# A change to a kernel

A Trainium2 kernel in Tile for eight cores. Each change is traced through the code before it is run; then its result is given, and at the end why.

## The inputs

From the reference program:

~~~python
kernel_name = 'mk_recurrent_d1_jaxref_r8_1856e0'
~~~

The reference program's inputs, by name, type and shape, before any split over the cores:

~~~text
L0_attn_x: bfloat16 [2, 1024, 512]
L0_attn_w_qkv: bfloat16 [1536, 512]
L0_attn_b_qkv: bfloat16 [1536]
L0_attn_w_out: bfloat16 [512, 512]
L0_attn_b_out: bfloat16 [512]
L0_ffn_w_gate: bfloat16 [8, 170, 64]
L0_ffn_w_up: bfloat16 [8, 170, 64]
L0_ffn_w_down: bfloat16 [8, 64, 170]
~~~

## The kernel

This version passes the check below.

~~~python
import numpy as np
import ml_dtypes
import concourse.bass as bass
import concourse.tile as tile
from concourse import replica_groups as rg
from concourse import mybir
from concourse.masks import make_identity
BF = mybir.dt.bfloat16
F32 = mybir.dt.float32
AF = mybir.ActivationFunctionType
ALU = mybir.AluOpType
AX = mybir.AxisListType
def input_shard_spec():
    return {"L0_attn_x": ("core_a", None, None)}
def _oct_struct():
    triples = [(1, 2, 3), (1, 4, 5), (1, 7, 6), (2, 4, 6), (2, 5, 7), (3, 4, 7), (3, 6, 5)]
    s = np.zeros((8, 8, 8), np.int64)
    s[0, 0, 0] = 1
    for i in range(1, 8):
        s[0, i, i] = 1
        s[i, 0, i] = 1
        s[i, i, 0] = -1
    for a, b, c in triples:
        for x, y, z in ((a, b, c), (b, c, a), (c, a, b)):
            s[x, y, z] = 1
            s[y, x, z] = -1
    return s
OCT = _oct_struct()
def _sign(i, k):
    return int(OCT[i ^ k, i, k])
def _tables():
    bf = ml_dtypes.bfloat16
    pos = np.arange(1024, dtype=np.float64)
    kal = np.zeros((4, 5, 4, 2, 1024), np.float32)
    qal = np.zeros((4, 5, 4, 2, 1024), np.float32)
    for r in range(4):
        for g in range(2):
            for j in range(4):
                v = (2.0 ** (-(8 * r + 2 * j + g + 1) / 4.0)) * pos
                a1 = v.astype(bf).astype(np.float64)
                a2 = (v - a1).astype(bf).astype(np.float64)
                a3 = (v - a1 - a2).astype(bf).astype(np.float64)
                kal[r, 0, j, g] = 1.0
                kal[r, 1, j, g] = a1
                kal[r, 2, j, g] = a2
                kal[r, 3, j, g] = a3
                kal[r, 4, j, g] = 1.0
                qal[r, 1:4, j, g] = 1.0
                qal[r, 4, j, g] = -v
    signs = np.zeros((128, 4), np.float32)
    for v, (s0, s1) in enumerate(((1, 1), (1, -1), (-1, 1), (-1, -1))):
        signs[:64, v] = s0
        signs[64:, v] = s1
    mk = np.zeros((128, 640), np.float32)
    for p in range(128):
        mk[p, 385 + p : 512] = -1e30
        mk[p, 512 : 512 + p] = -1e30
    return kal.astype(bf), qal.astype(bf), signs, mk.astype(bf)
VAR = {(1, 1): 0, (1, -1): 1, (-1, 1): 2, (-1, -1): 3}
def kernel(tc, ins, outs):
    nc = tc.nc
    x = ins["L0_attn_x"]
    wqkv = ins["L0_attn_w_qkv"]
    bqkv = ins["L0_attn_b_qkv"]
    wout = ins["L0_attn_w_out"]
    bout = ins["L0_attn_b_out"]
    wg, wu, wd = ins["L0_ffn_w_gate"], ins["L0_ffn_w_up"], ins["L0_ffn_w_down"]
    out = outs[0]
    kal_np, qal_np, signs_np, mk_np = _tables()
    t_kal = nc.inline_tensor(kal_np, name="t_kal")
    t_qal = nc.inline_tensor(qal_np, name="t_qal")
    t_signs = nc.inline_tensor(signs_np, name="t_signs")
    t_mk = nc.inline_tensor(mk_np, name="t_mk")
    groups = [list(range(8))]
    with (
        tc.sbuf_pool(name="const", bufs=1) as cp,
        tc.sbuf_pool(name="work", bufs=2) as wp,
        tc.sbuf_pool(name="pexp", bufs=12) as pp,
        tc.psum_pool(name="ps_s", bufs=5) as ps_s,
        tc.psum_pool(name="ps_o", bufs=1) as ps_o,
        tc.psum_pool(name="ps_m", bufs=2) as ps_m,
    ):
        pid = nc.sync.partition_id()
        r4 = pid % 4
        xt = cp.tile([128, 8, 512], BF, name="xt")
        xv = x[0].rearrange("(t p) d -> p t d", p=128)
        nc.sync.dma_start(out=xt[:, 0:2], in_=xv[:, 0:2])
        nc.scalar.dma_start(out=xt[:, 2:4], in_=xv[:, 2:4])
        nc.sync.dma_start(out=xt[:, 4:6], in_=xv[:, 4:6])
        nc.scalar.dma_start(out=xt[:, 6:8], in_=xv[:, 6:8])
        wq3 = cp.tile([128, 3, 512], BF, name="wq3")
        nc.sync.dma_start(
            out=wq3[:], in_=wqkv.rearrange("(k r) c -> r k c", k=3)[bass.ds(r4 * 128, 128)]
        )
        b3 = cp.tile([128, 3, 1], BF, name="b3")
        nc.sync.dma_start(
            out=b3[:], in_=bqkv.rearrange("(k r o) -> r k o", k=3, o=1)[bass.ds(r4 * 128, 128)]
        )
        mk = cp.tile([128, 640], BF, name="mk")
        nc.sync.dma_start(out=mk[:], in_=t_mk[:])
        ident = cp.tile([128, 128], BF, name="ident")
        eps = cp.tile([128, 1], F32, name="eps")
        nc.gpsimd.memset(eps[:], 1e-5)
        mhalf = cp.tile([128, 4], F32, name="mhalf")
        nc.gpsimd.memset(mhalf[:], -0.5)
        warm = cp.tile([128, 1], F32, name="warm")
        nc.scalar.activation(warm[:], eps[:], AF.Exp)
        make_identity(nc, ident[:])
        kaug = cp.tile([128, 2, 1024], BF, name="kaug")
        nc.gpsimd.memset(kaug[:].rearrange("p g q -> p (g q)").bitcast(F32), 0.0)
        qp = cp.tile([128, 2, 4, 1024], BF, name="qp")
        zeros = cp.tile([128, 512], BF, name="zeros")
        nc.vector.memset(zeros[:].bitcast(F32), 0.0)
        nc.vector.memset(qp[:, 0].rearrange("p j q -> p (j q)").bitcast(F32), 0.0)
        nc.gpsimd.memset(qp[:, 1].rearrange("p j q -> p (j q)").bitcast(F32), 0.0)
        wgu = cp.tile([85, 2, 2, 8, 64], BF, name="wgu")
        for m, w in enumerate((wg, wu)):
            for h in range(2):
                nc.sync.dma_start(out=wgu[:, m, h], in_=w.rearrange("j (h p) d -> h p j d", h=2)[h])
        wdn = cp.tile([128, 4, 170], BF, name="wdn")
        nc.sync.dma_start(out=wdn[:], in_=wd.rearrange("(t j) d o -> (j d) t o", j=2))
        nc.sync.dma_start(
            out=kaug[0:20], in_=t_kal[bass.ds(r4, 1)].rearrange("o r j g q -> (o r j) g q")
        )
        for j in range(4):
            nc.sync.dma_start(
                out=qp[j : 17 + j : 4, :, j],
                in_=t_qal[bass.ds(r4, 1)].rearrange("o r j g q -> (o r) j g q")[:, j],
            )
        signs = cp.tile([128, 4], F32, name="signs")
        nc.sync.dma_start(out=signs[:], in_=t_signs[:])
        ones_f = cp.tile([128, 128], F32, name="ones_f")
        nc.gpsimd.memset(ones_f[:], 1.0)
        ones_r = cp.tile([128, 128], BF, name="ones_r")
        nc.gpsimd.memset(ones_r[:], 0.0)
        nc.gpsimd.memset(ones_r[0:1, :], 1.0)
        mt = cp.tile([128, 8, 2, 128], BF, name="mt")
        vv = cp.tile([128, 8, 8, 18], BF, name="vv")
        nc.gpsimd.memset(vv[:, :, :, 16:18], 1.0)
        bias = cp.tile([128, 4], F32, name="bias")
        def st_tile(shape, dt):
            return ps_s.tile(shape, dt, name="st", tag="s")
        def s_tile(shape, dt):
            return ps_s.tile(shape, dt, name="s", tag="s")
        def m_tile(shape, dt):
            return ps_m.tile(shape, dt, name="m", tag="m")
        rr = [0]
        def h_tile(shape, dt):
            rr[0] ^= 1
            return (s_tile if rr[0] else st_tile)(shape, dt)
        mv = cp.tile([128, 8, 2], F32, name="mv")
        rstd = cp.tile([128, 8], F32, name="rstd")
        nmr = cp.tile([128, 8], F32, name="nmr")
        xn = cp.tile([128, 8, 512], BF, name="xn")
        xnT = cp.tile([128, 4, 1024], BF, name="xnT")
        xoT = cp.tile([128, 4, 4, 256], BF, name="xoT")
        def ln_stats(ts):
            for t in ts:
                st6 = wp.tile([128, 6], F32, name="st6", tag="st6", bufs=4)
                nc.vector.bn_stats(out=st6[:], in_=xt[:, t])
                nc.vector.bn_aggr(out=mv[:, t], in_=st6[:])
        def ln_rstd(a, b):
            ve = wp.tile([128, b - a], F32, name="ve", tag="ve")
            nc.vector.tensor_scalar(ve[:], mv[:, a:b, 1], 1e-5, None, op0=ALU.add)
            nc.gpsimd.tensor_tensor(rstd[:, a:b], ve[:], mhalf[:, 0 : b - a], op=ALU.pow)
        def ln_norm(a, b):
            nc.vector.scalar_tensor_tensor(
                out=nmr[:, a:b], in0=mv[:, a:b, 0], scalar=-1.0, in1=rstd[:, a:b], op0=ALU.mult, op1=ALU.mult
            )
            for t in range(a, b):
                nc.vector.tensor_scalar(
                    xn[:, t], xt[:, t], rstd[:, t : t + 1], nmr[:, t : t + 1], op0=ALU.mult, op1=ALU.add
                )
        busy = ps_o.tile([128, 512], F32, name="busy", tag="ops")
        def keep_warm(n):
            for _ in range(n):
                nc.tensor.matmul(busy[:], zeros[:, 0:128], zeros[:], start=True, stop=True)
        def xT(t):
            if t == 6:
                ps = ps_o.tile([128, 2, 4, 128], BF, name="busy2", tag="ops")
            else:
                ps = s_tile([128, 2, 4, 128], BF)
            for u in range(2):
                for c in range(4):
                    nc.tensor.transpose(ps[:, u, c], xn[:, t + u, 128 * c : 128 * c + 128], ident[:])
            return ps
        wqkT = cp.tile([128, 2, 4, 128], BF, name="wqkT")
        wvT = cp.tile([128, 4, 128], BF, name="wvT")
        perm = ident[:].rearrange("p (j g d) -> p g d j", j=4, g=2)
        permc = cp.tile([128, 128], BF, name="permc")
        def weight_turns():
            for kind in (0, 1):
                ps = h_tile([128, 4, 128], F32)
                for c in range(4):
                    nc.tensor.matmul(
                        ps[:, c].rearrange("p (g d j) -> p g d j", g=2, j=4), wq3[:, kind, 128 * c : 128 * c + 128], perm,
                        start=True, stop=True,
                    )
                nc.scalar.copy(wqkT[:, kind], ps[:])
        def bias_turn():
            ps = h_tile([128, 2], F32)
            nc.tensor.matmul(ps[:], permc[:], b3[:, 0:2].rearrange("p k o -> p (k o)"), start=True, stop=True)
            nc.scalar.copy(bias[:, 0:2], ps[:])
            nc.scalar.mul(bias[:, 3:4], ps[:, 0:1], 0.25)
            nc.gpsimd.tensor_copy(bias[:, 2:3], b3[:, 2])
        def value_turn():
            ps = h_tile([128, 4, 128], BF)
            for c in range(4):
                nc.tensor.transpose(ps[:, c], wq3[:, 2, 128 * c : 128 * c + 128], ident[:])
            nc.scalar.copy(wvT[:], ps[:])
        qd = [cp.tile([128, 1024], BF, name=f"qd{g}") for g in range(2)]
        def o_tile(shape, dt):
            return ps_o.tile(shape, dt, name="early", tag="ops")
        def proj_k(hf):
            cs = slice(512 * hf, 512 * hf + 512)
            ps = (m_tile if hf else h_tile)([128, 512], F32)
            for c in range(4):
                nc.tensor.matmul(ps[:], wqkT[:, 1, c], xnT[:, c, cs], start=(c == 0), stop=(c == 3))
            for g in range(2):
                gs = slice(64 * g, 64 * g + 64)
                if g == 0 or hf == 1:
                    nc.scalar.activation(kaug[64:128, g, cs], ps[gs], AF.Identity, bias=bias[gs, 1:2])
                else:
                    nc.vector.tensor_scalar(kaug[64:128, g, cs], ps[gs], bias[gs, 1:2], None, op0=ALU.add)
        def proj_q(hf):
            cs = slice(512 * hf, 512 * hf + 512)
            ps = (o_tile if hf else h_tile)([128, 512], F32)
            for c in range(4):
                nc.tensor.matmul(ps[:], wqkT[:, 0, c], xnT[:, c, cs], start=(c == 0), stop=(c == 3))
            for g in range(2):
                gs = slice(64 * g, 64 * g + 64)
                if g == 0 or hf == 1:
                    nc.scalar.activation(qd[g][64:128, cs], ps[gs], AF.Identity, bias=bias[gs, 3:4], scale=0.25)
                else:
                    nc.vector.tensor_scalar(
                        qd[g][64:128, cs], ps[gs], bias[gs, 0:1], 0.25, op0=ALU.add, op1=ALU.mult
                    )
            if hf == 0:
                spread_q(0)
        def spread_q(hf):
            cs = slice(512 * hf, 512 * hf + 512)
            for g in range(2):
                for j in range(4):
                    eng = (nc.sync, nc.gpsimd)[j % 2]
                    eng.dma_start(out=qp[64 + j : 128 : 4, g, j, cs], in_=qd[g][64 + j : 128 : 4, cs])
        def proj_v(hf):
            ps = (o_tile if hf else h_tile)([128, 4, 128], F32)
            for u in range(4):
                t = 4 * hf + u
                for c in range(4):
                    nc.tensor.matmul(
                        ps[:, u], xnT[:, c, 128 * t : 128 * t + 128], wvT[:, c], start=(c == 0), stop=(c == 3)
                    )
            nc.scalar.copy(
                vv[:, 4 * hf : 4 * hf + 4, :, 0:16], ps[:].rearrange("p u (h d) -> p u h d", h=8)
            )
        def turn(t, eng):
            ps = xT(t)
            eng(xnT[:, :, 128 * t : 128 * t + 256].rearrange("p c (u q) -> p u c q", u=2), ps[:])
        def own_dma(hf):
            if hf == 0:
                nc.sync.dma_start(out=xoT[:, :, 0, 0:128], in_=xnT[:, :, bass.ds(r4 * 128, 128)])
                return
            for i in range(2):
                nc.sync.dma_start(
                    out=xoT[:, :, 0, 128 + 64 * i : 192 + 64 * i], in_=xnT[:, :, bass.ds(768 - 256 * i + r4 * 64, 64)]
                )
        sums = cp.tile([128, 3], F32, name="sums")
        nc.gpsimd.memset(sums[:], 0.0)
        junk = cp.tile([128, 1024], BF, name="junk")
        mean = cp.tile([128, 3], F32, name="mean")
        thr = cp.tile([128, 3], F32, name="thr")
        inv = cp.tile([128, 3], F32, name="inv")
        off = cp.tile([128, 1], F32, name="off")
        nc.gpsimd.memset(off[:], -192.0)
        shift = cp.tile([128, 1], F32, name="shift")
        nc.gpsimd.memset(shift[:], 192.0)
        prod = cp.tile([128, 2], F32, name="prod")
        zhalf = prod[:, 1:2]
        tgu = cp.tile([85, 2, 2, 512], BF, name="tgu")
        wgu_f = wgu[:].rearrange("p m h j d -> p m h (j d)")
        tdn = cp.tile([128, 4, 192], BF, name="tdn")
        nc.gpsimd.memset(tdn[:, :, 170:192], 192.0)
        tT = cp.tile([128, 4, 2, 2, 170], BF, name="tT")
        aM = cp.tile([128, 4, 512], BF, name="aM")
        aR = cp.tile([128, 4, 512], BF, name="aR")
        woT = cp.tile([128, 4, 512], BF, name="woT")
        def absum(m):
            if m < 2:
                nc.scalar.activation(
                    junk[0:85], wgu[:, m].rearrange("p h j d -> p (h j d)"), AF.Abs, accum_out=sums[0:85, m : m + 1]
                )
                return
            nc.scalar.activation(
                junk[:, 0:680], wdn[:].rearrange("p t o -> p (t o)"), AF.Abs, accum_out=sums[:, 2:3]
            )
        def scales():
            ps = m_tile([128, 3], F32)
            nc.tensor.matmul(ps[:], ones_f[:], sums[:], start=True, stop=True)
            nc.vector.tensor_scalar(mean[:], ps[:], 1.0 / 87040.0, None, op0=ALU.mult)
            nc.vector.tensor_scalar(thr[:], mean[:], 0.5, None, op0=ALU.mult)
            nc.vector.reciprocal(inv[:], mean[:])
            nc.vector.tensor_mul(prod[:, 0:1], mean[:, 0:1], mean[:, 1:2])
            nc.vector.scalar_tensor_tensor(
                out=prod[:, 1:2], in0=prod[:, 0:1], scalar=0.25, in1=mean[:, 2:3], op0=ALU.mult, op1=ALU.mult
            )
        def variants(tt):
            ts = slice(128 * tt, 128 * tt + 128)
            for v in range(1, 4):
                nc.gpsimd.tensor_scalar(
                    xoT[:, :, v, ts], xoT[:, :, 0, ts], signs[:, v : v + 1], 1.0, op0=ALU.mult, op1=ALU.mult
                )
        def prep_gu(m):
            ps = m_tile([128, 4, 2, 86], BF)
            for jp in range(4):
                for h in range(2):
                    nc.tensor.transpose(
                        ps[:, jp, h, 0:85], tgu[:, m, h, 128 * jp : 128 * jp + 128], ident[0:85, 0:85]
                    )
            nc.scalar.activation(
                tT[:, :, 0, m].rearrange("p j (h o) -> p j h o", h=2), ps[:, :, :, 0:85], AF.Identity, bias=off[:]
            )
            nc.sync.dma_start(out=tT[0:64, :, 1, m], in_=tT[64:128, :, 0, m])
            nc.sync.dma_start(out=tT[64:128, :, 1, m], in_=tT[0:64, :, 0, m])
        def prep_wo(c2):
            ps = m_tile([128, 2, 4, 128], BF)
            for u in range(2):
                c = 2 * c2 + u
                for t in range(4):
                    nc.tensor.transpose(ps[:, u, t], wo[:, t, 128 * c : 128 * c + 128], ident[:])
            nc.scalar.copy(woT[:, 2 * c2 : 2 * c2 + 2], ps[:].rearrange("p u t c -> p u (t c)"))
        def prep_dn():
            ps = m_tile([128, 4, 128], BF)
            pr = m_tile([128, 4, 2, 64], F32)
            for t in range(4):
                nc.tensor.transpose(ps[:, t], tdn[:, t, 0:128], ident[:])
            for t in range(4):
                for b in range(2):
                    for u in range(2):
                        jj = b ^ u
                        nc.tensor.matmul(
                            pr[64 * b : 64 * b + 64, t, u], tdn[:, t, 128:192], ident[:, 64 * jj : 64 * jj + 64],
                            start=True, stop=True, skip_group_check=True,
                        )
            psf = ps[:].rearrange("p t c -> p (t c)")
            nc.scalar.activation(aM[:, 0], psf, AF.Identity, bias=off[:])
            nc.scalar.activation(aR[:, 0], pr[:].rearrange("p t u d -> p (t u d)"), AF.Identity, bias=off[:])
            nc.gpsimd.tensor_scalar(aM[:, 1], aM[:, 0], -1.0, 1.0, op0=ALU.mult, op1=ALU.mult)
            nc.gpsimd.tensor_copy(aM[:, 2:4], aM[:, 0:2])
            for v in range(1, 4):
                nc.gpsimd.tensor_scalar(aR[:, v], aR[:, 0], signs[:, v : v + 1], 1.0, op0=ALU.mult, op1=ALU.mult)
        engs = {mybir.EngineType.PE, mybir.EngineType.Activation, mybir.EngineType.DVE}
        manual = tc.manual_schedule(engines=engs)
        manual.__enter__()
        tb4 = nc.tensor.partition_id() // 4 * 4
        nc.gpsimd.tensor_copy(permc[:].rearrange("p (g d j) -> p g d j", g=2, j=4), perm)
        ln_stats([0, 1])
        ln_rstd(0, 2)
        ln_stats([2, 3])
        ln_rstd(2, 4)
        nc.gpsimd.memset(mt[:].rearrange("p t g c -> p (t g c)").bitcast(F32), 0.0)
        ln_norm(0, 2)
        ln_norm(2, 4)
        ln_stats([4])
        keep_warm(14)
        weight_turns()
        turn(0, nc.scalar.copy)
        turn(2, nc.vector.tensor_copy)
        bias_turn()
        ln_stats([5])
        value_turn()
        absum(0)
        keep_warm(3)
        ln_stats([6])
        wo = cp.tile([128, 4, 512], BF, name="wo")
        nc.sync.dma_start(out=wo[:], in_=wout.rearrange("(t p) c -> p t c", p=128))
        xo = cp.tile([128, 2, 512], BF, name="xo")
        nc.sync.dma_start(out=xo[:, 0], in_=x[0, bass.ds(r4 * 128, 128), :])
        for i in range(2):
            nc.sync.dma_start(out=xo[64 * i : 64 * i + 64, 1], in_=x[0, bass.ds(768 - 256 * i + r4 * 64, 64), :])
        bo = cp.tile([128, 512], BF, name="bo")
        nc.gpsimd.memset(bo[:].bitcast(F32), 0.0)
        nc.sync.dma_start(out=bo[0:1, :], in_=bout.rearrange("(o c) -> o c", o=1))
        proj_q(0)
        proj_k(0)
        ln_stats([7])
        ln_rstd(4, 8)
        own_dma(0)
        variants(0)
        proj_v(0)
        absum(2)
        prep_wo(0)
        keep_warm(2)
        absum(1)
        gout = cp.tile([128, 2, 512], F32, name="gout")
        hbs = [cp.tile([128, 8, 128], BF, name=f"hb{t}") for t in range(2)]
        hrs = [cp.tile([128, 4, 2, 64], BF, name=f"hr{t}") for t in range(2)]
        hTs = [cp.tile([128, 12, 128], BF, name=f"hT{t}") for t in range(2)]
        for t in range(2):
            nc.gpsimd.memset(hrs[t][:, :, :, 42:64], 0.0)
        def hparts(tt, k):
            return (hbs[tt][:, k], slice(0, 128)), (hrs[tt][:, k // 2, k % 2, 0:42], slice(128, 170))
        def gate(tt, k):
            ps = m_tile([128, 2, 170], F32)
            for c in range(4):
                J = (2 * c) ^ k
                v = VAR[(_sign(2 * c, k), _sign(2 * c + 1, k))]
                nc.tensor.matmul(
                    ps[:], xoT[:, c, v, 128 * tt : 128 * tt + 128], tT[:, J // 2, J % 2],
                    start=(c == 0), stop=(c == 3),
                )
            th = wp.tile([128, 170], F32, name="th", tag="th", bufs=4)
            nc.scalar.activation(th[:], ps[:, 0], AF.Tanh, scale=thr[:, 0:1])
            if tt == 1 and k >= 7:
                pr = wp.tile([128, 170], F32, name="pr", tag="pr")
                nc.vector.scalar_tensor_tensor(
                    out=pr[:], in0=th[:], scalar=1.0, in1=ps[:, 0], op0=ALU.add, op1=ALU.mult
                )
                for dst, cs in hparts(tt, k):
                    nc.vector.tensor_mul(dst, pr[:, cs], ps[:, 1, cs])
                return
            gu = wp.tile([128, 2, 170], F32, name="gu", tag="gu", bufs=4)
            nc.scalar.copy(gu[:], ps[:])
            pr = wp.tile([128, 170], F32, name="pr", tag="pr")
            nc.gpsimd.tensor_mul(pr[:], gu[:, 0], gu[:, 1])
            pt_ = wp.tile([128, 170], F32, name="pt_", tag="pt_")
            nc.gpsimd.tensor_mul(pt_[:], pr[:], th[:])
            for dst, cs in hparts(tt, k):
                nc.gpsimd.tensor_add(dst, pt_[:, cs], pr[:, cs])
        def hturn(tt, q):
            ps = m_tile([128, 6, 128], BF)
            for u in range(6):
                n = 6 * q + u
                src = hbs[tt][:, n] if n < 8 else hrs[tt][:, n - 8].rearrange("p a o -> p (a o)")
                nc.tensor.transpose(ps[:, u], src, ident[:])
            (nc.vector.tensor_copy if tt else nc.scalar.copy)(hTs[tt][:, 6 * q : 6 * q + 6], ps[:])
        def down(tt, kk):
            ps = m_tile([128, 128], F32)
            out2 = ps[:].rearrange("p (a d) -> p a d", a=2)
            mm = []
            for n in range(12):
                blocks = []
                for k in (2 * kk, 2 * kk + 1):
                    if n < 8:
                        blocks.append((n ^ k) + (0 if _sign(n, k) > 0 else 8))
                    else:
                        i = 2 * (n - 8)
                        blocks.append((i ^ k) + 8 * VAR[(_sign(i, k), _sign(i + 1, k))])
                src = (aM if n < 8 else aR)[:].rearrange("p s (j d) -> p (s j) d", d=64)
                b0, b1 = blocks
                if n < 8 and b1 < b0:
                    b1 += 16
                if b1 > b0:
                    mm.append((out2, n, src[:, b0 : b1 + 1 : b1 - b0]))
                else:
                    mm.append((out2[:, 0], n, src[:, b0]))
                    mm.append((out2[:, 1], n, src[:, b1]))
            for x, (dst, n, rhs) in enumerate(mm):
                nc.tensor.matmul(
                    dst, hTs[tt][:, n], rhs, start=(x == 0), stop=(x == len(mm) - 1), skip_group_check=True
                )
            tz = wp.tile([128, 128], F32, name="tz", tag="tz")
            nc.scalar.activation(tz[:], ps[:], AF.Tanh, scale=zhalf)
            nc.vector.scalar_tensor_tensor(
                out=gout[:, tt, 128 * kk : 128 * kk + 128], in0=tz[:], scalar=1.0, in1=ps[:], op0=ALU.add, op1=ALU.mult
            )
        def tern_shift(m):
            if m == 0:
                nc.scalar.activation(tgu[:, m], wgu_f[:, m], AF.Identity, scale=inv[0:85, m : m + 1], bias=shift[0:85])
            else:
                nc.gpsimd.tensor_scalar(tgu[:, m], wgu_f[:, m], inv[0:85, m : m + 1], 192.0, op0=ALU.mult, op1=ALU.add)
        def tern_clip(m):
            nc.vector.tensor_scalar(tgu[:, m], tgu[:, m], 193.0, 191.0, op0=ALU.min, op1=ALU.max)
        def dn_shift():
            nc.gpsimd.tensor_scalar(tdn[:, :, 0:170], wdn[:], inv[:, 2:3], 192.0, op0=ALU.mult, op1=ALU.add)
        def dn_clip():
            nc.vector.tensor_scalar(tdn[:, :, 0:170], tdn[:, :, 0:170], 193.0, 191.0, op0=ALU.min, op1=ALU.max)
        def ffn_pieces():
            P = [(prep_gu, 0), (prep_gu, 1), (prep_dn,)] + [(gate, 0, k) for k in range(8)]
            P += [(gate, 1, 0), None, (gate, 1, 1), (hturn, 0, 0), (gate, 1, 2), (hturn, 0, 1)]
            P += [(down, 0, k) for k in range(4)]
            P += [(gate, 1, k) for k in range(3, 8)] + [None, (hturn, 1, 0), (hturn, 1, 1)]
            P += [(down, 1, k) for k in range(4)]
            return P
        XW = (128, 128, 64)
        osend = [cp.tile([128, 8, w], BF, name=f"osend{h}") for h, w in enumerate(XW)]
        orecv = [cp.tile([128, 8, w], BF, name=f"orecv{h}") for h, w in enumerate(XW)]
        nc.gpsimd.memset(osend[1][:, :, 0:64], 0.0)
        def s_banks(c):
            if c == 0:
                return [[(0, 0, 128, 0), (1, 0, 256, 128)]]
            if c == 1:
                return [[(0, 0, 384, 0)], [(1, 0, 512, 0)]]
            if c == 2:
                return [[(0, 0, 512, 0)], [(1, 0, 512, 0)], [(0, 512, 128, 0), (1, 512, 256, 128)]]
            return [[(0, 0, 512, 0)], [(1, 0, 512, 0)], [(0, 512, 384, 0)], [(1, 512, 512, 0)]]
        pms = {}
        def s_bank(c, g, segs, j):
            ps = s_tile([128, 512], F32)
            for i, (u, lo, n, off) in enumerate(segs):
                q0 = 128 * (2 * c + u)
                nc.tensor.matmul(
                    ps[:, off : off + n], qp[:, g, j, q0 : q0 + 128], kaug[:, g, lo : lo + n], start=(i == 0),
                    stop=True, skip_group_check=True,
                )
            for u, lo, n, off in segs:
                if c < 2:
                    if (c, g) not in pms:
                        pms[c, g] = wp.tile([128, 2, 4], F32, name="pm1", tag="pm1")
                    dst = pms[c, g][:, u, j : j + 1]
                else:
                    if (c, g) not in pms:
                        pms[c, g] = wp.tile([128, 2, 4, 2], F32, name="pm", tag="pm")
                    dst = pms[c, g][:, u, j, lo // 512 : lo // 512 + 1]
                if lo + n == 128 * (2 * c + u) + 128:
                    mj = wp.tile([128, 512], BF, name="mj", tag="mj")
                    nc.vector.tensor_tensor_reduce(
                        out=mj[:, 0:n], in0=ps[:, off : off + n], in1=mk[:, 512 - n : 512], scale=1.0, scalar=-3e38,
                        op0=ALU.add, op1=ALU.max, accum_out=dst,
                    )
                else:
                    nc.vector.tensor_reduce(out=dst, in_=ps[:, off : off + n], axis=AX.X, op=ALU.max)
        def max_combine(c, g):
            if c >= 2:
                nc.vector.tensor_reduce(
                    out=mt[:, 2 * c : 2 * c + 2, g, 0:4],
                    in_=pms[c, g][:], axis=AX.X, op=ALU.max, negate=True,
                )
            else:
                nc.vector.tensor_scalar(mt[:, 2 * c : 2 * c + 2, g, 0:4], pms[c, g][:], -1.0, None, op0=ALU.mult)
        def max_post(c, g, eng2=nc.sync):
            ps = m_tile([128, 2, 128], BF)
            for u in range(2):
                nc.tensor.transpose(ps[:, u], mt[:, 2 * c + u, g], ident[:])
            mr = wp.tile([4, 256], BF, name="mr", tag="mr")
            nc.vector.tensor_copy(mr[:], ps[0:4].rearrange("p u q -> p (u q)"))
            for j in range(4):
                eng = nc.sync if j % 2 == 0 else eng2
                eng.dma_start(out=qp[j : j + 1, g, j, 256 * c : 256 * c + 256], in_=mr[j : j + 1])
        def st_unit(c, g, j, kp):
            ps = st_tile([128, 512], F32)
            for kk in range(2):
                kb = 2 * kp + kk
                q0 = 256 * c + (128 if (kp == c and kk == 1) else 0)
                n = 256 * (c + 1) - q0
                nc.tensor.matmul(
                    ps[:, 256 * kk : 256 * kk + n], kaug[:, g, 128 * kb : 128 * kb + 128],
                    qp[:, g, j, q0 : q0 + n], start=(kk == 0), stop=(kp < c), skip_group_check=True,
                )
            return ps
        def st_exp(c, g, j, kp, ps):
            w = 512 if kp < c else 384
            if kp == c:
                for kk in range(2):
                    nc.tensor.matmul(
                        ps[:, 256 * kk : 256 * kk + 128], ident[:], mk[:, 512:640], start=False, stop=True,
                        skip_group_check=True,
                    )
            pt = pp.tile([128, 512], BF, name="pt", tag="pt")
            nc.scalar.activation(pt[:, 0:w], ps[:, 0:w], AF.Exp)
            return pt
        def pv(c, g, j, kp, pt, ops):
            for kk in range(2):
                kb = 2 * kp + kk
                for u in range(1 if (kp == c and kk == 1) else 0, 2):
                    col = 256 * kk + (0 if (kp == c and kk == 1) else 128 * u)
                    nc.tensor.matmul(
                        ops[:, u, 2 * j + g, 0:17], pt[:, col : col + 128], vv[:, kb, 2 * j + g, 0:17],
                        start=False, stop=False, skip_group_check=True,
                    )
        def norm_heads(on, ops, a, b):
            rc = wp.tile([128, 2, 8, 1], F32, name="rc", tag="rc")
            nc.vector.reciprocal(rc[:, :, a:b], ops[:, :, a:b, 16:17])
            nc.vector.tensor_mul(
                on[:, :, a:b], ops[:, :, a:b, 0:16], rc[:, :, a:b].to_broadcast([128, 2, b - a, 16])
            )
        lasts = []
        def norm_chunk(c, ops):
            on = lasts.pop() if lasts else wp.tile([128, 2, 8, 16], BF, name="on", tag="on")
            norm_heads(on, ops, 7 if c == 3 else 0, 8)
            return on
        def send_chunk(c, on):
            ps = m_tile([128, 2, 128], BF)
            for u in range(2):
                nc.tensor.transpose(ps[:, u], on[:, u].rearrange("p h d -> p (h d)"), ident[:])
            src = ps[:].rearrange("p (o u) f -> p o (u f)", o=1).to_broadcast([128, 2, 256])
            if c < 2:
                dst = osend[0][:].rearrange("p (b s) f -> p b s f", b=2)[:, :, 2 * c : 2 * c + 2]
            else:
                dst = osend[c - 1][:, :, XW[c - 1] - 64 :].rearrange("p (b s) f -> p b s f", b=2)
                src = src.rearrange("p b (s f) -> p b s f", f=64)
            if c < 2:
                src = src.rearrange("p b (s f) -> p b s f", f=128)
            nc.vector.tensor_scalar(dst, src, bias[:, 2:3], None, op0=ALU.add)
        def exchange_half(h):
            with tc.collective(replica_groups=groups, shared_outs=[orecv[h][:]], sems=1) as cc:
                (recv,) = cc.sems
                inc = cc.remote_dma_broadcast_einops(
                    orecv[h][:], osend[h][:], remote_sem=recv, rearrange="R p S f -> S p R f"
                )
                cc.wait_inc(recv, inc, acquire=[orecv[h][:]])
        def out_matmuls(ps, h, cs):
            M = XW[h]
            nc.tensor.matmul(ps, ones_r[:, 0:M], bo[:, cs], start=True, stop=False, skip_group_check=True)
            for R in range(4):
                nc.tensor.matmul(
                    ps, orecv[h][:, bass.ds(tb4 + R, 1)].rearrange("p o f -> p (o f)"), woT[:, R, cs],
                    start=False, stop=(R == 3), skip_group_check=True,
                )
        def out_steps(ps, h):
            for cs in (slice(0, 256), slice(256, 512)):
                nc.tensor.matmul(ps[:, cs], ones_r[:], bo[:, cs], start=True, stop=False, skip_group_check=True)
                yield
                for R in range(4):
                    nc.tensor.matmul(
                        ps[:, cs], orecv[h][:, bass.ds(tb4 + R, 1)].rearrange("p o f -> p (o f)"), woT[:, R, cs],
                        start=False, stop=(R == 3), skip_group_check=True,
                    )
                    yield
        def finish_half(h, parts, engs, early=None):
            n = 512 // parts
            M = XW[h]
            w = 64 if h else 128
            tt = min(h, 1)
            rs = slice(M - w, M)
            first = (0, 512, 768)[h]
            yos = [cp.tile([128, n], BF, name=f"yown{h}{i}") for i in range(parts)]
            yas = [cp.tile([128, 8, n], BF, name=f"yall{h}{i}") for i in range(parts)]
            with tc.collective(replica_groups=groups, shared_outs=[t[rs] for t in yas], sems=parts) as cc:
                incs = []
                for i in range(parts):
                    cs = slice(n * i, n * i + n)
                    ps = early or m_tile([128, n], F32)
                    if early is None:
                        out_matmuls(ps[0:M], h, cs)
                    sg = wp.tile([128, n], BF, name="sg", tag="sg")
                    nc.vector.scalar_tensor_tensor(
                        out=sg[rs], in0=ps[rs], scalar=zhalf[rs], in1=gout[rs, tt, cs], op0=ALU.mult, op1=ALU.mult
                    )
                    nc.vector.tensor_add(
                        yos[i][rs], sg[rs], xo[rs, tt, cs]
                    )
                    incs.append(
                        cc.remote_dma_broadcast_einops(
                            yas[i][rs], yos[i][rs], remote_sem=cc.sems[i], repeat="R p f -> S p R f"
                        )
                    )
                for i in range(parts):
                    cc.wait_inc(cc.sems[i], incs[i], acquire=[yas[i][rs]])
            if h == 1:
                late.append(lambda: store(h, parts, n, w, rs, first, yas, engs))
            else:
                store(h, parts, n, w, rs, first, yas, engs)
        yl = [cp.tile([128, 8, 256], BF, name=f"yl{i}") for i in range(2)]
        def finish_last():
            for t in yl:
                nc.gpsimd.memset(t[:].rearrange("p r f -> p (r f)").bitcast(F32), 0.0)
            rs = slice(0, 64)
            yos = [cp.tile([128, 256], BF, name=f"yown2{i}") for i in range(2)]
            with tc.collective(replica_groups=groups, shared_outs=[t[rs] for t in yl], sems=2) as cc:
                for i in range(2):
                    cs = slice(256 * i, 256 * i + 256)
                    ps = m_tile([128, 256], F32)
                    out_matmuls(ps[rs], 2, cs)
                    sg = wp.tile([128, 256], BF, name="sg", tag="sg")
                    nc.vector.scalar_tensor_tensor(
                        out=sg[rs], in0=ps[rs], scalar=zhalf[rs], in1=gout[rs, 1, cs], op0=ALU.mult, op1=ALU.mult
                    )
                    nc.vector.tensor_add(yos[i][rs], sg[rs], xo[rs, 1, cs])
                for arm in tc.SwitchCoreId([mybir.EngineType.Pool]):
                    rank = arm.logical % 8
                    first = arm.logical - rank
                    phys = [rg.logical_to_physical_core_id(first + r, arm.node_id_4) for r in range(8)]
                    masks = [rg.get_dma_mask_from_physical(p, phys[0]) for p in phys]
                    to = rg.PhysicalAddress.from_phys(phys[0], node_id=arm.node_id_4)
                    for i in range(2):
                        cc.remote_dma(
                            yl[i][rs, rank], yos[i][rs], remote_sem=cc.sems[i], pid=to.pnc, routing_id=to.rid,
                            dma_engine_mask=masks[rank],
                        )
                    if rank == 0:
                        for i in range(2):
                            cc.wait_inc(
                                cc.sems[i], sum(bin(m).count("1") for m in masks), acquire=[yl[i][rs]]
                            )
            store(2, 2, 256, 64, rs, 768, yl, (nc.sync, nc.gpsimd))
        late = []
        def store(h, parts, n, w, rs, first, yas, engs):
            for i in range(parts):
                cs = slice(n * i, n * i + n)
                for b in range(2):
                    engs[b].dma_start(
                        out=out[b, first : first + 4 * w, cs].rearrange("(r p) d -> p r d", p=w),
                        in_=yas[i][rs, 4 * b : 4 * b + 4],
                    )
        def fill_gen():
            for p in ffn_pieces():
                if p is not None:
                    p[0](*p[1:])
                yield
        order = (0, 1, 2, 3)
        steps = [(c, g) for c in order for g in range(2)]
        units = [(c, g, j, kp) for c, g in steps[:-1] for kp in range(c + 1) for j in range(4)]
        units += [(3, 1, j, kp) for j in range(4) for kp in range(4)]
        sbanks = [(c, g, i, j) for c, g in steps for i in range(len(s_banks(c))) for j in range(4)]
        fill = fill_gen()
        opss = {}
        posts, sends, pend = [], [], []
        state = {"s": 0}
        now = [0]
        def do_s():
            if state["s"] == len(sbanks):
                return
            c, g, i, j = sbanks[state["s"]]
            state["s"] += 1
            s_bank(c, g, s_banks(c)[i], j)
            if i == len(s_banks(c)) - 1 and j == 3:
                max_combine(c, g)
                posts.append((now[0] + (2 if c < 2 else 3), c, g))
        def do_pv(c, g, j, kp, pt):
            if c not in opss:
                opss[c] = ps_o.tile([128, 2, 8, 17], F32, name="ops", tag="ops")
                nc.tensor.matmul(
                    opss[c][:].rearrange("p a b d -> p (a b d)"), zeros[:, 0:128], zeros[:, 0:272], start=True, stop=False,
                    skip_group_check=True,
                )
            pv(c, g, j, kp, pt, opss[c])
            if (c, g, j, kp) == (3, 1, 2, 3):
                lasts.append(wp.tile([128, 2, 8, 16], BF, name="on", tag="on"))
                norm_heads(lasts[0], opss[c], 0, 7)
            if (g, j, kp) == (1, 3, c):
                sends.append((now[0] + 5, c, norm_chunk(c, opss[c])))
        def do_send():
            _, c, on = sends.pop(0)
            send_chunk(c, on)
            if c > 0:
                exchange_half(c - 1)
            if c == 3:
                nc.scalar.copy(warm[:], osend[2][:, 0, 0:1])
                late.pop()()
        for _ in range(4):
            do_s()
        ln_norm(4, 8)
        scales()
        max_post(*posts.pop(0)[1:], nc.gpsimd)
        turn(4, nc.vector.tensor_copy)
        turn(6, nc.scalar.copy)
        tern_shift(0)
        tern_shift(1)
        do_s()
        proj_q(1)
        proj_k(1)
        dn_shift()
        for _ in range(3):
            do_s()
        own_dma(1)
        variants(1)
        proj_v(1)
        prep_wo(1)
        max_post(*posts.pop(0)[1:], nc.gpsimd)
        spread_q(1)
        tern_clip(0)
        tern_clip(1)
        dn_clip()
        for _ in range(2):
            do_s()
        S_MARKS = ((0, 10), (9, 24), (18, 36), (30, 48), (43, 64), (58, 80))
        F_MARKS = ((0, 0), (1, 1), (4, 3), (6, 3), (22, 15), (50, 26), (75, 36))
        def ramp(marks, i):
            for (a, x), (b, y) in zip(marks, marks[1:]):
                if i <= b:
                    return x + -(-(y - x) * (i - a) // (b - a))
            return marks[-1][1]
        def tick(n):
            ps = s_tile([128, 256], F32)
            for _ in range(n):
                nc.tensor.matmul(ps[:], zeros[:, 0:128], zeros[:, 0:256], start=True, stop=True)
        NF = len(ffn_pieces())
        filled = 0
        LAG = 3
        hold = 0
        for i, (c, g, j, kp) in enumerate(units):
            now[0] = i
            pt = st_exp(c, g, j, kp, st_unit(c, g, j, kp))
            while posts and posts[0][0] <= i:
                max_post(*posts.pop(0)[1:])
            while sends and sends[0][0] <= i:
                do_send()
            if i in (41, 70):
                early = m_tile([128, 512], F32)
                mms = out_steps(early, int(i == 70))
            if i in (41, 42):
                for _ in range(5):
                    next(mms)
            if 70 <= i <= 74:
                next(mms), next(mms)
            if i in (42, 74):
                h = int(i == 74)
                finish_half(h, 1, (nc.scalar, nc.scalar) if h else (nc.gpsimd, nc.gpsimd), early)
            pend.append((c, g, j, kp, pt))
            want_s = ramp(S_MARKS, i + 1)
            want_f = ramp(F_MARKS, i + 1)
            while True:
                more = False
                if state["s"] < min(want_s, len(sbanks)):
                    do_s()
                    more = True
                if filled < min(want_f, NF):
                    next(fill, None)
                    filled += 1
                    more = True
                if not more:
                    break
            n = 0
            while len(pend) > LAG and n < 2 and i >= hold:
                last = pend[0][1:4] == (1, 3, pend[0][0])
                do_pv(*pend.pop(0))
                n += 1
                if last:
                    hold = i + 4
        while pend:
            do_pv(*pend.pop(0))
        tick(3)
        while sends:
            do_send()
        tick(8)
        manual.__exit__(None, None, None)
        finish_last()
~~~

## The check

Each version is built for the chip and then run in the instruction-level simulator with its race detector on. The run must end, and the outputs must be finite and agree with the reference within bounds. A version can fail by a data race, a semaphore race, a deadlock, NaN or inf, wrong values, a read of memory that it has not written, or a refusal by the build. The simulator fills memory that was never written with NaN and refuses most reads of bytes that still belong to an earlier tile. Tile gives a tile its slot at its first write; tiles of one tag take their slots in the order in which the code first writes them, while other ready work may be reordered; a deadlock over slots is found when the kernel is built.

## Change 1, to the kernel above

~~~diff
--- before.py
+++ after.py
@@ -741,20 +741,24 @@
         for _ in range(4):
             do_s()
         ln_norm(4, 8)
-        scales()
+        keep_warm(5)
         max_post(*posts.pop(0)[1:], nc.gpsimd)
+        do_s()
         turn(4, nc.vector.tensor_copy)
         turn(6, nc.scalar.copy)
+        do_s()
+        scales()
         tern_shift(0)
         tern_shift(1)
-        do_s()
+        keep_warm(2)
         proj_q(1)
         proj_k(1)
         dn_shift()
-        for _ in range(3):
+        for _ in range(2):
             do_s()
         own_dma(1)
         variants(1)
+        keep_warm(2)
         proj_v(1)
         prep_wo(1)
         max_post(*posts.pop(0)[1:], nc.gpsimd)
~~~

### Trace

1. The hunk, in order.
 - `scales()` before the first `max_post` becomes `keep_warm(5)`: writes of tile `busy` (pool `ps_o`, tag "ops", bufs=1).
 - A `do_s()` is added after `max_post`, and another after `turn(6, ...)`. Both use tag "s" of `ps_s` (5 slots).
 - `scales()` now sits after the turns (tag "m", `ps_m`, 2 slots).
 - The `do_s()` after `tern_shift(1)` becomes `keep_warm(2)`, and the later loop shrinks from 3 to 2.
 - `keep_warm(2)` is added between `variants(1)` and `proj_v(1)`.

2. `do_s` counts. `s_banks(0)` has one bank, so `sbanks` starts with 4 entries for (0,0) and 4 for (0,1). The first loop of 4 finishes (0,0) and appends one post. The first `max_post(*posts.pop(0)[1:], ...)` takes it. Afterwards there were 1+3=4 calls; now there are 1+1+2=4. So (0,1) j=3 still runs `max_combine(0,1)` and appends its post before the second pop. The final `for _ in range(2)` starts (1,0) as before. The count closes.

3. Does a moved `do_s` read unwritten data? (0,1) reads `qp[:, 1, j, 0:256]` and `kaug[:, 1, 0:256]`. Those come from `proj_q(0)` with `spread_q(0)`, and from `proj_k(0)`, all traced earlier. `mk` is loaded at the top. Nothing from columns 512 onward is needed, so the calls may precede `proj_k(1)`.

4. Does moving `scales()` strand a reader? It writes `mean`, `thr`, `inv`, `prod`. The first reader is `tern_shift(0)` through `scale=inv[0:85, m : m + 1]`, which follows it directly. `dn_shift` and the gates come later. Its input `sums` comes from the three `absum` calls, all earlier. In tag "m" the order becomes max_post, scales, `proj_k(1)`. Each tile is read out by its own function before the second next one is needed, so two slots suffice.

5. Tag "s" ordering. The sequence is now s_bank, the `turn(4)` tile, s_bank. Each tile is drained by a DVE or ACT instruction issued right after its matmuls, and 5 slots rotate. `turn(4)` needs `xn` from `ln_norm(4, 8)`, which precedes it on DVE. No cycle appears here.

6. Tag "ops", one slot. `busy = ps_o.tile([128, 512], F32, name="busy", tag="ops")` is created once, and every `keep_warm` writes that same object through `nc.tensor.matmul(busy[:], ...)`. In the kernel above the uses are `keep_warm(14)`, `(3)` and `(2)`, all ahead of `turn(6, ...)`. `xT(6)` then takes `busy2` in the same tag, and `proj_q(1)` and `proj_v(1)` take `early` tiles through `o_tile`, followed by `opss`.

7. First new use, `keep_warm(5)`: it precedes `turn(6)`, so `busy` still owns the slot and its last access stays ahead of `busy2`. That one is harmless.

8. Second new use, `keep_warm(2)` after `tern_shift(1)`: does `busy` still own its bank? By trace order `busy2` was first written by `nc.tensor.transpose(ps[:, u, c], ...)` in `turn(6)`. A tile is released only after all its accessors, and `busy` now has accessors after that transpose. With one slot, the transpose into `busy2` must wait for the release of `busy`. That release waits for the `keep_warm(2)` matmuls.

9. Could those matmuls go first? They are on PE, and `engs = {mybir.EngineType.PE, ...}` is passed to `tc.manual_schedule(engines=engs)`, entered before this code and left only near the end. PE is thus meant to keep the written order: transposes of `turn(6)`, then `keep_warm(2)`. The transposes wait for a slot that is freed only by instructions behind them on the same queue. The cycle is closed.

10. Third new use, before `proj_v(1)`: this lies behind `proj_q(1)`, whose `early` tile also needs the single slot. It extends the life of `busy` past a second tile and forms the same cycle again. Even if the `busy2` case were reordered, the `early` tile of `proj_q(1)` would be stuck likewise.

11. Might this surface as a stale access or a race instead? That would need the slot given to `busy2` while `busy` still has pending accesses. Release depends on all accessors, so the slot is not given; allocation stalls first.

12. Ranking. The counts, data order and tags "s" and "m" hold. The certain fault is the late reuse of `busy` across `busy2` and `early` in a one-slot tag with PE order fixed. It does not depend on timing, and the build should find a slot deadlock before any simulation.

Verdict before the run: it deadlocks (chance of passing: 4 in 100).

### Result

The version deadlocked.

~~~text
concourse.bass_interp.DeadlockException: Deadlock detected!
Tile busy2_454 (needed by I-455, InstMatmult from kernel.py::185) is waiting for a slot of tag 'ops' of pool 'ps_o' (bufs=1); all of that tag's slots are held by busy_172.
If the tiles on a line above must be live at the same time, raise bufs= for their tag or give some of them another tag.
Core 0, ins I-456, InstMatmult from kernel.py::185 deadlocked waiting for instruction I-455, InstMatmult from kernel.py::185 to start in instruction I-456
Core 0, ins I-457, InstMatmult from kernel.py::185 deadlocked waiting for instruction I-456, InstMatmult from kernel.py::185 to start in instruction I-457
Core 0, ins I-459, InstMatmult from kernel.py::185 deadlocked waiting for instruction I-458, InstMatmult from kernels/tile_own_d
~~~

## Trying a fix

Steps 8 and 9 found it: `busy2_454`, needed by I-455, waits for the one `ops` slot held by `busy_172`; I-456 and I-457 queue behind; the I-459 line is cut. A fresh tile per `keep_warm` call ends each lifetime there, also curing step 10.

~~~diff
--- before.py
+++ after.py
@@ -172,6 +172,6 @@
                     xn[:, t], xt[:, t], rstd[:, t : t + 1], nmr[:, t : t + 1], op0=ALU.mult, op1=ALU.add
                 )
-        busy = ps_o.tile([128, 512], F32, name="busy", tag="ops")
         def keep_warm(n):
+            busy = ps_o.tile([128, 512], F32, name="busy", tag="ops")
             for _ in range(n):
                 nc.tensor.matmul(busy[:], zeros[:, 0:128], zeros[:], start=True, stop=True)
~~~

Every `ops` tile now finishes before the next is first written: four warm tiles, `busy2`, warm tile, `early`, warm tile, `early`, the `opss` tiles. The late warm matmuls wait only for ACT reads written earlier. Nothing reads a warm tile, but the kernel above already relies on such a tile, `busy`, being released before `busy2`. The bank total is unchanged. The remaining risk is a second fault in the moved `do_s` or `scales` calls, whose order looks sound. Chance of passing: 92 in 100.

The patched version passed the check.

The run confirms that per-call tiles remove the slot deadlock and that the moved calls hid no second fault; the patched version was not run on a chip. The patch cures the fault and keeps every line of the change. Each late `keep_warm(2)` must now wait for ACT to read the preceding `busy2` or `early` tile. Another repair would give only the two late calls tiles of tag "s", as in `tick`.

## Why change 1 failed

A tile is released only after its last accessor, so in a one-slot tag no other tile may be first written before that accessor in the order PE must keep. The rule comes from the pool's `bufs=1`, the fixed PE order and the message. Before the change, `keep_warm(14)`, `(3)` and `(2)` all preceded `turn(6, nc.scalar.copy)`, so `busy` could end first.

On a chip. The build stops while the instructions are being ordered, so no program exists and nothing reaches a chip.

The trace in hindsight. The verdict before the run was right and rests on the reported cause. Step 8 decided it, with step 9 fixing the PE order; both hold. Recounted: one plus one plus two `do_s` calls follow the first four, as step 2 has it, and the three older `keep_warm` calls precede `turn(6)`.

Step 9 rested partly on a guess, since what `manual_schedule` enforces is not printed; the deadlock itself, with `busy_172` still holding the slot, supports it. The printed part of the message does not show step 10's second cycle, through the `early` tile of `proj_q(1)`. The patched version has neither cycle, because each call ends its own tile. It keeps `keep_warm(5)`, but with a tile of its own.

To carry over. When a call that writes a long-lived tile is added in a manually ordered stretch, check that no other tile of its one-slot tag is first written between the tile's earlier uses and the new one.
